# A change to a kernel

A Trainium2 kernel in Tile for eight cores. Each change is traced through the code before it is run; then its result is given, and at the end why.

## The inputs

From the reference program:

~~~python
kernel_name = 'mk_adj_preln_d2_adj_r2_e12f38'
~~~

The reference program's inputs, by name, type and shape, before any split over the cores:

~~~text
x: bfloat16 [10000, 128]
adj: bfloat16 [10000, 10000]
L0_gnn_item_feat: bfloat16 [10000, 128]
L0_gnn_W_item: bfloat16 [128, 128]
L0_gnn_b_item: bfloat16 [128]
L0_gnn_W_user: bfloat16 [128, 128]
L0_gnn_b_user: bfloat16 [128]
L1_gnn_gcn_w: bfloat16 [128, 128]
L1_gnn_gcn_b: bfloat16 [128]
L1_gnn_ln_g: bfloat16 [128]
L1_gnn_ln_b: bfloat16 [128]
L1_gnn_w_in: bfloat16 [128, 512]
L1_gnn_conv_w: bfloat16 [256, 4]
L1_gnn_conv_b: bfloat16 [256]
L1_gnn_w_xp: bfloat16 [256, 40]
L1_gnn_w_dt: bfloat16 [8, 256]
L1_gnn_b_dt: bfloat16 [256]
L1_gnn_A_log: bfloat16 [256, 16]
L1_gnn_D_skip: bfloat16 [256]
L1_gnn_w_out: bfloat16 [256, 128]
~~~

## The kernel

This version passes the check below.

~~~python
import numpy as np
import concourse.bass as bass
from concourse import mybir
BF = mybir.dt.bfloat16
F32 = mybir.dt.float32
ACT = mybir.ActivationFunctionType
ALU = mybir.AluOpType
GROUPS = [list(range(8))]
W = 1250
NCH = 10
START = [128 * k for k in range(9)] + [1122]
NSP = 28
EPS = 1e-5
PB = [(0, 448), (448, 448), (896, 354)]
CARRY = [7, 6, 3]
def input_shard_spec():
    c8 = ("core_a", "core_b", "hbm")
    return {"x": (c8, None), "L0_gnn_item_feat": (c8, None)}
def plan(nsp, h0=24.0, t_dma=12.0, lat=4.5):
    LD, TR, P1, P2 = 2.1, 1.78, 5.45, 1.07
    nb = 4 * NCH
    eng = {"PE": 12.0, "DVE": 14.0, "ACT": 14.0}
    done = {}
    out = []
    free = [(0.0, i) for i in range(nsp)]
    slot = {}
    ld_end = []
    dma = t_dma
    for b in range(4):
        dma += LD
        ld_end.append(dma)
    p2_left = [(i, m) for i in range(NCH) for m in range(5)]
    p2_cnt = [0] * NCH
    chains = {}
    nextb = 0
    nextp1 = 0
    pend = {"PE": [], "DVE": [], "ACT": []}
    CH = [("relu", "ACT", .3), ("xp", "PE", .2), ("st", "DVE", .3), ("rs", "ACT", .22), ("xc", "DVE", .27), ("mn", "ACT", .5)]
    GC = [("z2", "ACT", .3), ("g", "PE", .2), ("rr", "ACT", .3), ("stg", "DVE", .3), ("rsg", "ACT", .22), ("hn", "DVE", .2),
          ("tp", "PE", .1), ("ht", "ACT", .3)]
    XL = [("xs", "DVE", 3.4), ("xr", "ACT", .22), ("xn", "DVE", .1)] + [("xa%d" % k, "ACT", .6) for k in range(NCH)]
    def add(seq, idx, key, t):
        if idx < len(seq):
            nm, e, d = seq[idx]
            pend[e].append((t, nm, d, seq, idx, key))
        elif seq is CH:
            done["H1", key] = t + lat
        elif seq is XL:
            done["h0T"] = t
    add(XL, 0, 0, 22.0)
    while p2_left or any(pend.values()) or nextp1 < NCH:
        best = None
        for e in ("PE", "DVE", "ACT"):
            cand = []
            for it in pend[e]:
                cand.append((max(eng[e], it[0]), 0, it[0], ("p", it)))
            if e == "DVE" and nextb < nb:
                c, rb = divmod(nextb, 4)
                ok = True
                t = ld_end[nextb] + 2.0 if nextb < len(ld_end) else 1e9
                if rb == 0:
                    if len(free) >= 5:
                        t = max(t, sorted(free)[4][0])
                    else:
                        ok = False
                if ok:
                    cand.append((max(eng[e], t), 1, t, ("tr", c, rb)))
            if e == "PE":
                if nextp1 < NCH and ("tr", nextp1) in done:
                    t = max(done["tr", nextp1] + .2, h0)
                    cand.append((max(eng[e], t), 1, t, ("p1", nextp1)))
                for (i, m) in p2_left:
                    if ("p1", i) in done and ("H1", 2 * m) in done and ("H1", 2 * m + 1) in done:
                        t = max(done["H1", 2 * m], done["H1", 2 * m + 1], done["p1", i])
                        cand.append((max(eng[e], t), 2, (i, m), ("p2", i, m)))
            if cand:
                first = min(c[0] for c in cand)
                cand = [c for c in cand if c[0] <= first + 1e-9]
                cand.sort(key=lambda c: c[1])
                lo = [c for c in cand if c[1] == cand[0][1]]
                lo.sort(key=lambda c: c[2])
                pick = lo[0]
                if best is None or pick[0] < best[0]:
                    best = (pick[0], e, pick[3])
        t, e, job = best
        if job[0] == "p":
            it = job[1]
            pend[e].remove(it)
            eng[e] = t + it[2]
            out.append((t, it[1], it[5]))
            add(it[3], it[4] + 1, it[5], eng[e] + .3)
        elif job[0] == "tr":
            c, rb = job[1:]
            if rb == 0:
                free.sort()
                for m in range(5):
                    slot[c, m] = free.pop(0)[1]
            eng[e] = t + TR
            out.append((t, "tr", (c, rb)))
            nextb += 1
            if len(ld_end) < nb:
                dma = max(dma, eng[e]) + LD
                ld_end.append(dma)
            if rb == 3:
                done["tr", c] = eng[e]
        elif job[0] == "p1":
            c = job[1]
            eng[e] = t + P1
            out.append((t, "p1", c))
            done["p1", c] = eng[e]
            nextp1 += 1
            add(CH, 0, c, max(eng[e] + .2, done.get("h0T", 0)))
        else:
            i, m = job[1:]
            eng[e] = t + P2
            out.append((t, "p2", (i, m)))
            p2_left.remove((i, m))
            free.append((eng[e], slot[i, m]))
            p2_cnt[i] += 1
            if p2_cnt[i] == 5:
                add(GC, 0, i, eng[e] + .2)
    out.sort(key=lambda o: o[0])
    return out, slot
def kernel(tc, ins, outs):
    nc = tc.nc
    out = outs[0]
    adj = ins["adj"]
    pid = nc.partition_id()
    rowbase = nc.snap(pid * W)
    haloexpr = nc.s_assert_within(nc.snap((pid > 0) * (pid * W - 3)), 0, 8747)
    ident_d = nc.inline_tensor(np.eye(128, dtype=np.float32), name="ident_c")
    mk = np.zeros((8, 128, 16), np.float32)
    for c in range(8):
        mk[c, :, 0:8] = (np.arange(8) < c).astype(np.float32)[None, :]
        mk[c, :, 8] = 1.0 if c > 0 else 0.0
    mask_d = nc.inline_tensor(mk, name="mask_c")
    keep_cm = tc.sbuf_pool(name="keep", bufs=1, side="left")
    keep = keep_cm.__enter__()
    tp_cm = tc.sbuf_pool(name="tp", bufs=1, side="left", reuse_waits="tile")
    tpool = tp_cm.__enter__()
    st_cm = tc.sbuf_pool(name="st", bufs=1, side="right", reuse_waits="tile")
    stp = st_cm.__enter__()
    pm_cm = tc.psum_pool(name="pm", bufs=1, side="left")
    pm = pm_cm.__enter__()
    pa_cm = tc.psum_pool(name="pa", bufs=1, side="right", reuse_waits="tile")
    pa = pa_cm.__enter__()
    def misc(shape, dt, name):
        return pm.tile(shape, dt, name=name, tag="misc", bufs=3)
    def load(name, shape, ap, dt=BF, eng=None):
        t = keep.tile(shape, dt, name=name)
        (eng or nc.gpsimd).dma_start(t[:], ap)
        return t
    def chunked(t, src, eng):
        for two in range(2):
            sl = slice(64 * two, 64 * two + 64)
            eng.dma_start(t[sl, 0:9, :], src[0:1152, :].rearrange("(k m two) d -> two m k d", m=64, two=2)[two])
            eng.dma_start(t[sl, 9, :], src[1122:1250, :].rearrange("(m two) d -> two m d", two=2)[two])
    warm = keep.tile([128, 2], F32, name="warm")
    nc.vector.memset(warm[:, 0:1], 1.0)
    nc.scalar.activation(warm[:, 1:2], warm[:, 0:1], ACT.Abs_reciprocal_sqrt)
    identf = keep.tile([128, 128], F32, name="identf")
    nc.scalar.dma_start(identf[:], ident_d[:, :])
    item = stp.tile([128, NCH, 128], BF, name="item", tag="item")
    chunked(item, ins["L0_gnn_item_feat"], nc.sync)
    wi = load("wi", [128, 128], ins["L0_gnn_W_item"][:, :], eng=nc.scalar)
    bi = load("bi", [1, 128], ins["L0_gnn_b_item"][:].unsqueeze(0), eng=nc.scalar)
    xin = stp.tile([128, NCH, 128], BF, name="xin")
    wu = load("wu", [128, 128], ins["L0_gnn_W_user"][:, :], eng=nc.scalar)
    bu_b = load("bu_b", [128, 1], ins["L0_gnn_b_user"][:].rearrange("(p o) -> p o", o=1), eng=nc.scalar)
    bu = keep.tile([128, 1], F32, name="bu")
    nc.vector.tensor_copy(bu[:], bu_b[:])
    An = keep.tile([128, 2, 16], F32, name="An")
    def load_rows(raw, dst_r0, n, row):
        for a in range(4):
            nc.sync.dma_start(
                raw[32 * a + dst_r0: 32 * a + dst_r0 + n, :], adj[bass.ds(row, n), 2500 * a: 2500 * (a + 1)]
            )
    def load_block(c, rb):
        raw = stp.tile([128, 2500], BF, name="raw", tag="raw", bufs=4)
        r0 = START[c] + 32 * rb
        if c == 9 and rb == 0:
            load_rows(raw, 0, 3, haloexpr)
            load_rows(raw, 3, 29, rowbase + r0 + 3)
        else:
            load_rows(raw, 0, 32, rowbase + r0)
        return raw
    ident = keep.tile([128, 128], BF, name="ident")
    nc.vector.tensor_copy(ident[:], identf[:])
    ones = keep.tile([1, 512], BF, name="ones")
    nc.vector.memset(ones[:], 1.0)
    epst = keep.tile([128, 1], F32, name="epst")
    nc.vector.memset(epst[:], EPS)
    T = tpool.tile([128, NSP, 8, 128, 2], BF, name="T")
    H1 = tpool.tile([128, NCH, 2, 4, 128], BF, name="H1")
    H0 = stp.tile([128, NCH, 2, 4, 128], BF, name="H0")
    mine0 = stp.tile([128, NCH, 128], BF, name="mine0", tag="mine")
    x1 = keep.tile([128, NCH, 128], F32, name="x1")
    hT = keep.tile([128, 3 + W], BF, name="hT")
    p2 = [pa.tile([128, 4, 128], F32, name="p2_%d" % i) for i in range(3)]
    def transposed(src, name):
        ps = misc([128, 128], BF, name + "p")
        nc.tensor.transpose(ps[:], src, ident[:])
        return ps
    def rstd(mv, n, name):
        r = stp.tile([128, n], F32, name=name, tag="rstd%d" % n, bufs=3)
        nc.scalar.activation(r[:], mv, ACT.Abs_reciprocal_sqrt, bias=epst[:], scale=1.0)
        return r
    def stats(src, mv):
        st = stp.tile([128, 6], F32, name="bst", tag="bst", bufs=4)
        nc.vector.bn_stats(st[:], src)
        nc.vector.bn_aggr(mv, st[:])
    coll_cm = tc.collective(replica_groups=GROUPS, shared_outs=[H0[:], H1[:]], sems=NCH + 1)
    cc = coll_cm.__enter__()
    def send(dst, src, sem, pattern, **sizes):
        return cc.remote_dma_broadcast_einops(dst, src, remote_sem=sem, repeat=pattern, sizes=sizes or None)
    sched_cm = tc.manual_schedule(
        engines={mybir.EngineType.PE, mybir.EngineType.DVE, mybir.EngineType.Activation, mybir.EngineType.Pool}
    )
    sched_cm.__enter__()
    wiT = stp.tile([128, 128], BF, name="wiT")
    nc.vector.tensor_copy(wiT[:], transposed(wi[:], "wiT")[:])
    tot = 0
    for k0 in range(0, NCH, 4):
        n = min(4, NCH - k0)
        itp = misc([128, 4, 128], BF, "itp")
        itT = stp.tile([128, 4, 128], BF, name="itT", tag="itT", bufs=2)
        ps = misc([128, 4, 128], F32, "hps")
        for j in range(n):
            nc.tensor.transpose(itp[:, j, :], item[:, k0 + j, :], ident[:])
        nc.vector.tensor_copy(itT[:, 0:n, :], itp[:, 0:n, :])
        for j in range(n):
            nc.tensor.matmul(ps[:, j, :], itT[:, j, :], wiT[:], start=True, stop=False)
            nc.tensor.matmul(ps[:, j, :], ones[:, 0:128], bi[:], start=False, stop=True)
        nc.scalar.copy(mine0[:, k0:k0 + n, :], ps[:, 0:n, :])
        if k0 + n == NCH:
            nc.vector.memset(mine0[0:15, 9, :], 0.0)
            nc.vector.memset(mine0[64:79, 9, :], 0.0)
        for j in range(n):
            tot += send(H0[:, k0 + j].rearrange("p a b d -> p (a b) d"), mine0[:, k0 + j, :], cc.sems[NCH], "R (e q) d -> S (R q) e d", e=8, q=16)
    cc.wait_inc(cc.sems[NCH], tot, acquire=[H0[:]])
    mine1 = stp.tile([128, NCH, 128], BF, name="mine1", tag="mine")
    wuT = stp.tile([128, 128], BF, name="wuT")
    nc.vector.tensor_copy(wuT[:], transposed(wu[:], "wuT")[:])
    late = []
    def f32col(name, ap2d, shape, eng=None):
        raw = keep.tile(shape, BF, name=name + "_b")
        (eng or nc.gpsimd).dma_start(raw[:], ap2d)
        t = keep.tile(shape, F32, name=name)
        late.append((t, raw))
        return t
    mask = keep.tile([128, 16], F32, name="mask")
    nc.gpsimd.dma_start(mask[:], mask_d[bass.ds(pid, 1), :, :].rearrange("o p k -> (o p) k"))
    gw = load("gw", [128, 128], ins["L1_gnn_gcn_w"][:, :])
    gb = load("gb", [1, 128], ins["L1_gnn_gcn_b"][:].unsqueeze(0))
    lg = f32col("lg", ins["L1_gnn_ln_g"][:].rearrange("(p o) -> p o", o=1), [128, 1])
    lb = f32col("lb", ins["L1_gnn_ln_b"][:].rearrange("(p o) -> p o", o=1), [128, 1])
    cb = f32col("cb", ins["L1_gnn_conv_b"][:].rearrange("(s p) -> p s", p=128), [128, 2])
    bdt = f32col("bdt", ins["L1_gnn_b_dt"][:].rearrange("(s p) -> p s", p=128), [128, 2])
    Dk = f32col("Dk", ins["L1_gnn_D_skip"][:].rearrange("(s p) -> p s", p=128), [128, 2])
    Al = f32col("Al", ins["L1_gnn_A_log"][:, :].rearrange("(s p) n -> p s n", p=128), [128, 2, 16])
    w_in = load("w_in", [128, 512], ins["L1_gnn_w_in"][:, :])
    w_xp = load("w_xp", [128, 2, 40], ins["L1_gnn_w_xp"][:, :].rearrange("(s p) f -> p s f", p=128))
    w_dt = load("w_dt", [8, 256], ins["L1_gnn_w_dt"][:, :])
    w_out = load("w_out", [128, 2, 128], ins["L1_gnn_w_out"][:, :].rearrange("(s p) f -> p s f", p=128))
    cwb = stp.tile([128, 1024], BF, name="cwb")
    nc.gpsimd.dma_start(
        cwb[:], ins["L1_gnn_conv_w"][:, :].rearrange("c k -> (c k)").unsqueeze(0).to_broadcast([128, 1024])
    )
    wk = keep.tile([128, 4, 256], BF, name="wk")
    lbm = keep.tile([128, 2], F32, name="lbm")
    diagD = keep.tile([128, 2, 128], BF, name="diagD")
    def late_constants():
        for t, raw in late:
            nc.gpsimd.tensor_copy(t[:], raw[:])
        for k in range(4):
            nc.gpsimd.tensor_tensor(
                wk[:, k, :], w_in[:, 0:256], cwb[:].rearrange("p (c k) -> p k c", k=4)[:, k, :], op=ALU.mult
            )
        nc.gpsimd.tensor_tensor(lbm[:, 0:1], lg[:], mask[:, 8:9], op=ALU.mult)
        nc.gpsimd.tensor_tensor(lbm[:, 1:2], lb[:], mask[:, 8:9], op=ALU.mult)
        for s in range(2):
            nc.gpsimd.tensor_scalar(diagD[:, s, :], ident[:], Dk[:, s:s + 1], None, op0=ALU.mult)
        nc.scalar.activation(An[:], Al[:], ACT.Exp)
        nc.gpsimd.tensor_scalar(An[:], An[:], -1.0, None, op0=ALU.mult)
    order, slot = plan(NSP)
    st = {}
    mv0 = stp.tile([128, NCH, 2], F32, name="mv0")
    rs0 = stp.tile([128, NCH], F32, name="rs0")
    nm0 = stp.tile([128, NCH], F32, name="nm0")
    h0 = stp.tile([128, NCH, 128], BF, name="h0", tag="item")
    h0T = stp.tile([128, NCH, 128], BF, name="h0T")
    def do_xs(_):
        for k in range(NCH):
            stats(xin[:, k, :], mv0[:, k, :])
    def do_xr(_):
        nc.scalar.activation(rs0[:], mv0[:, :, 1], ACT.Abs_reciprocal_sqrt, bias=epst[:], scale=1.0)
    def do_xn(_):
        nc.vector.scalar_tensor_tensor(nm0[:], mv0[:, :, 0], -1.0, rs0[:], op0=ALU.mult, op1=ALU.mult)
    def do_xa(k):
        nc.scalar.activation(h0[:, k, :], xin[:, k, :], ACT.Relu, bias=nm0[:, k:k + 1], scale=rs0[:, k:k + 1])
        if k:
            do_xt(k - 1)
        if k == NCH - 1:
            do_xt(k)
    def do_xt(k):
        nc.scalar.copy(
            h0T[:, k, :].rearrange("p (m two) -> p two m", two=2),
            transposed(h0[:, k, :], "h0")[:].rearrange("p (two m) -> p two m", two=2),
        )
    raws = {}
    def do_tr(key):
        c, rb = key
        raw = raws.pop(key)
        nxt = 4 * c + rb + 4
        rf = raw[:].bitcast(F32).rearrange("p (R x) -> p R x", R=2)
        for m, j0, nt, s in [(0, 0, 8, 0), (1, 0, 8, 128), (2, 0, 8, 256), (3, 0, 8, 384), (4, 0, 4, 512), (4, 4, 4, 561)]:
            o = T[:, slot[c, m]].bitcast(F32).rearrange("p t i r -> p t (i r)")
            nc.vector.transpose(
                o[:, j0:j0 + nt, 32 * rb:32 * (rb + 1)],
                rf[:, :, s:s + 16 * nt].rearrange("p R (t q) -> p t R q", q=16),
            )
        if nxt < 4 * NCH:
            raws[divmod(nxt, 4)] = load_block(*divmod(nxt, 4))
    def do_p1(c):
        p1 = pa.tile([128, 128], F32, name="p1", tag="p1", bufs=2)
        for jc in range(NCH):
            for t in range(4):
                for par in range(2):
                    nc.tensor.matmul(
                        p1[:], H0[:, jc, par, t, :], T[:, slot[c, jc // 2], (jc % 2) * 4 + t, :, par],
                        start=(jc == 0 and t == 0 and par == 0), stop=False,
                    )
        st["p1", c] = p1
    def do_relu(c):
        p1 = st.pop(("p1", c))
        nc.tensor.matmul(p1[:], wuT[:], h0T[:, c, :], start=False, stop=True)
        rT = stp.tile([128, 128], BF, name="rT", tag="rT", bufs=2)
        nc.scalar.activation(
            rT[:].rearrange("p (two m) -> p m two", two=2), p1[:].rearrange("p (m two) -> p m two", two=2),
            ACT.Relu, bias=bu[:], scale=1.0,
        )
        st["rT", c] = rT
    def do_xp(c):
        xp = misc([128, 128], F32, "xp")
        nc.tensor.matmul(xp[:], st.pop(("rT", c))[:], ident[:], start=True, stop=False)
        nc.tensor.matmul(xp[:], ident[:], xin[:, c, :], start=False, stop=True)
        st["xp", c] = xp
    def do_st(c):
        mv = stp.tile([128, 2], F32, name="mv", tag="mv", bufs=4)
        stats(st["xp", c][:], mv[:])
        st["mv", c] = mv
    def do_rs(c):
        st["r", c] = rstd(st["mv", c][:, 1:2], 1, "rs1")
    def do_xc(c):
        xc = stp.tile([128, 128], F32, name="xc", tag="xc", bufs=2)
        nc.vector.tensor_scalar(xc[:], st["xp", c][:], st["mv", c][:, 0:1], 0.0, op0=ALU.subtract, op1=ALU.max)
        if c == 9:
            nc.vector.memset(xc[0:15, :], 0.0)
            nc.vector.memset(xc[64:79, :], 0.0)
        st["xc", c] = xc
    def do_mn(c):
        nc.scalar.activation(mine1[:, c, :], st["xc", c][:], ACT.Copy, scale=st["r", c][:])
        inc = send(H1[:, c].rearrange("p a b d -> p (a b) d"), mine1[:, c, :], cc.sems[c], "R (e q) d -> S (R q) e d", e=8, q=16)
        cc.wait_inc(cc.sems[c], inc, acquire=[H1[:, c]])
        nc.scalar.copy(x1[:, c, :], st["xp", c][:])
    def do_p2(key):
        ic, m = key
        sl = slot[ic, m]
        dst = p2[ic % 3][:, ic // 3, :]
        for jt in range(8):
            for par in range(2):
                nc.tensor.matmul(
                    dst, H1[:, 2 * m + jt // 4, par, jt % 4, :], T[:, sl, jt, :, par],
                    start=False, stop=(m == 4 and jt == 7 and par == 1), skip_group_check=True,
                )
    def do_z2(ic):
        z2 = stp.tile([128, 128], BF, name="z2", tag="z2", bufs=3)
        nc.scalar.copy(z2[:], p2[ic % 3][:, ic // 3, :])
        st["z2", ic] = z2
    def do_g(ic):
        g = misc([128, 128], F32, "g")
        nc.tensor.matmul(g[:], st["z2", ic][:], gw[:], start=True, stop=False)
        nc.tensor.matmul(g[:], ones[:, 0:128], gb[:], start=False, stop=True)
        st["g", ic] = g
    def do_rr(ic):
        rr = stp.tile([128, 128], F32, name="rr", tag="rr", bufs=3)
        nc.scalar.activation(rr[:], st["g", ic][:], ACT.Relu)
        st["rr", ic] = rr
    def do_stg(ic):
        mv = stp.tile([128, 2], F32, name="mvg", tag="mv", bufs=4)
        stats(st["rr", ic][:], mv[:])
        st["mvg", ic] = mv
    def do_rsg(ic):
        st["rg", ic] = rstd(st["mvg", ic][:, 1:2], 1, "rsg")
    def do_hn(ic):
        hn = stp.tile([128, 128], BF, name="hn", tag="hn", bufs=3)
        nc.vector.tensor_scalar(hn[:], st["rr", ic][:], st["mvg", ic][:, 0:1], st["rg", ic][:], op0=ALU.subtract, op1=ALU.mult)
        st["hn", ic] = hn
    def do_tp(ic):
        st["tp", ic] = transposed(st["hn", ic][:], "hn")
    def do_ht(ic):
        tp = st["tp", ic]
        lo = 0
        if ic == 9:
            nc.vector.tensor_scalar(hT[:, 0:3], tp[:, 0:3], lbm[:, 0:1], lbm[:, 1:2], op0=ALU.mult, op1=ALU.add)
            lo = 30
        r0 = 3 + START[ic]
        nc.scalar.activation(hT[:, r0 + lo:r0 + 128], tp[:, lo:128], ACT.Identity, bias=lb[:], scale=lg[:])
    for i in range(3):
        nc.vector.memset(p2[i][:], 0.0)
    steps = {k[3:]: f for k, f in list(locals().items()) if k.startswith("do_")}
    for b in range(4):
        raws[divmod(b, 4)] = load_block(*divmod(b, 4))
    chunked(xin, ins["x"], nc.scalar)
    lated = False
    for (_, nm, key) in order:
        if nm.startswith("xa"):
            do_xa(int(nm[2:]))
            continue
        steps[nm](key)
        if nm == "mn" and not lated:
            late_constants()
            lated = True
    sched_cm.__exit__(None, None, None)
    coll_cm.__exit__(None, None, None)
    pa_cm.__exit__(None, None, None)
    st_cm.__exit__(None, None, None)
    tp_cm.__exit__(None, None, None)
    pr_cm = tc.sbuf_pool(name="pr", bufs=1, side="right", reuse_waits="tile")
    pr = pr_cm.__enter__()
    sb_cm = tc.sbuf_pool(name="ph2", bufs=1, side="left", reuse_waits="tile")
    sb = sb_cm.__enter__()
    dr_cm = tc.tile_pool(name="dr", bufs=1, space=bass.MemoryType.DRAM)
    dr = dr_cm.__enter__()
    ps_cm = tc.psum_pool(name="ps", bufs=1, side="right", reuse_waits="tile")
    ps_ = ps_cm.__enter__()
    u = [pr.tile([128, W], BF, name="u%d" % s) for s in range(2)]
    sz = [pr.tile([128, W], BF, name="sz%d" % s) for s in range(2)]
    dt = [pr.tile([128, W], F32, name="dt%d" % s) for s in range(2)]
    S = [pr.tile([128, W], F32, name="S%d" % s) for s in range(2)]
    v = [pr.tile([128, W], BF, name="v%d" % s) for s in range(2)]
    dbc = pr.tile([40, W], BF, name="dbc")
    dbc_d = dr.tile([40, W], BF, name="dbc_d")
    onesf = pr.tile([128, 448], BF, name="onesf")
    nc.gpsimd.memset(onesf[:], 1.0)
    yp = ps_.tile([128, 2560], F32, name="yp")
    nc.vector.memset(yp[:, 1024:1536], 0.0)
    YT = [[(0, 512), (512, 512), (1024, 226)], [(0, 286), (286, 512), (798, 452)]]
    def mm():
        return misc([128, 512], F32, "mm")
    for (t0, n) in PB:
        for s in range(2):
            q = mm()
            for k in range(4):
                nc.tensor.matmul(q[:, 0:n], wk[:, k, s * 128:(s + 1) * 128], hT[:, t0 + k:t0 + k + n], start=(k == 0), stop=(k == 3))
            nc.scalar.activation(u[s][:, t0:t0 + n], q[:, 0:n], ACT.Silu, bias=cb[:, s:s + 1], scale=1.0)
        q = mm()
        for s in range(2):
            nc.tensor.matmul(q[0:40, 0:n], w_xp[:, s, :], u[s][:, t0:t0 + n], start=(s == 0), stop=(s == 1))
        nc.vector.tensor_copy(dbc[:, t0:t0 + n], q[0:40, 0:n])
        nc.sync.dma_start(dbc_d[:, t0:t0 + n], dbc[:, t0:t0 + n])
        for s in range(2):
            q = mm()
            nc.tensor.matmul(q[:, 0:n], w_in[:, 256 + s * 128:256 + (s + 1) * 128], hT[:, 3 + t0:3 + t0 + n], start=True, stop=True)
            nc.scalar.activation(sz[s][:, t0:t0 + n], q[:, 0:n], ACT.Silu)
        for s in range(2):
            q = mm()
            nc.tensor.matmul(q[:, 0:n], w_dt[:, s * 128:(s + 1) * 128], dbc[0:8, t0:t0 + n], start=True, stop=True)
            nc.scalar.activation(dt[s][:, t0:t0 + n], q[:, 0:n], ACT.Softplus, bias=bdt[:, s:s + 1], scale=1.0)
        for s in range(2):
            nc.vector.tensor_tensor(v[s][:, t0:t0 + n], dt[s][:, t0:t0 + n], u[s][:, t0:t0 + n], op=ALU.mult)
            nc.vector.tensor_tensor_scan(
                S[s][:, t0:t0 + n], onesf[:, 0:n], dt[s][:, t0:t0 + n],
                0.0 if t0 == 0 else S[s][:, t0 - 1:t0], op0=ALU.mult, op1=ALU.add,
            )
    for s in range(2):
        for (t0, n) in YT[s]:
            nc.tensor.matmul(
                yp[:, s * W + t0:s * W + t0 + n], diagD[:, s, :], u[s][:, t0:t0 + n],
                start=(n > 286), stop=False, skip_group_check=True,
            )
    def accum(s, lhsT, src, stop):
        for (t0, n) in YT[s]:
            nc.tensor.matmul(
                yp[:, s * W + t0:s * W + t0 + n], lhsT, src[:, t0:t0 + n],
                start=False, stop=stop, skip_group_check=True,
            )
    EC = {}
    st_all = [sb.tile([128, 8, 2 * g + 2], F32, name="st_all%d" % i) for i, g in enumerate(CARRY)]
    fa = sb.tile([128, NCH, 8, 128], BF, name="fa")
    coll_cm = tc.collective(
        replica_groups=GROUPS, shared_outs=[t[:] for t in st_all] + [fa[:]], sems=len(CARRY) + NCH
    )
    cc = coll_cm.__enter__()
    def carry(g, n0, GN):
        sa = st_all[g]
        hm = sb.tile([128, 2, GN, 8], F32, name="hm%d" % g)
        Pm = sb.tile([128, 2, GN, 8], F32, name="Pm%d" % g)
        Sm = sb.tile([128, 2, 8], F32, name="Sm%d" % g)
        hin = sb.tile([128, 2, GN, 8], F32, name="hin%d" % g)
        for s in range(2):
            nc.vector.tensor_tensor(Sm[:, s, :], sa[:, :, 2 * GN + s], mask[:, 0:8], op=ALU.mult)
            nc.vector.tensor_tensor(
                hm[:, s], sa[:, :, s * GN:(s + 1) * GN].rearrange("p k n -> p n k"),
                mask[:, 0:8].unsqueeze(1).to_broadcast([128, GN, 8]), op=ALU.mult,
            )
            nc.vector.tensor_tensor(
                Pm[:, s], Sm[:, s, :].unsqueeze(1).to_broadcast([128, GN, 8]),
                An[:, s, n0:n0 + GN].unsqueeze(2).to_broadcast([128, GN, 8]), op=ALU.mult,
            )
        nc.scalar.activation(Pm[:], Pm[:], ACT.Exp)
        nc.vector.memset(Pm[:, :, :, 0:1], 0.0)
        fl = "p s n k -> p (s n k)"
        nc.vector.tensor_tensor_scan(
            hin[:].rearrange(fl), Pm[:].rearrange(fl), hm[:].rearrange(fl), 0.0, op0=ALU.mult, op1=ALU.add
        )
        for j in range(GN):
            n_ = n0 + j
            for s in range(2):
                dg = sb.tile([128, 128], BF, name="dg", tag="dg", bufs=4)
                nc.vector.tensor_scalar(dg[:], ident[:], hin[:, s, j, 7:8], None, op0=ALU.mult)
                accum(s, dg[:], EC[n_, s], n_ == 15)
    waiting = None
    n_ = 0
    for g, GN in enumerate(CARRY):
        n0 = n_
        st_out = sb.tile([128, 2 * GN + 2], F32, name="st_out%d" % g)
        for s in range(2):
            nc.vector.tensor_copy(st_out[:, 2 * GN + s:2 * GN + s + 1], S[s][:, W - 1:W])
        for j in range(GN):
            Bb = sb.tile([128, W], BF, name="Bb", tag="Bb", bufs=2)
            nc.sync.dma_start(Bb[:], dbc_d[8 + n_:9 + n_, :].to_broadcast([128, W]))
            Cb = sb.tile([128, W], BF, name="Cb", tag="Cb", bufs=3)
            nc.sync.dma_start(Cb[:], dbc_d[24 + n_:25 + n_, :].to_broadcast([128, W]))
            for s in range(2):
                a = sb.tile([128, W], F32, name="a", tag="a", bufs=2)
                nc.scalar.activation(a[:], dt[s][:], ACT.Exp, scale=An[:, s, n_:n_ + 1])
                b = sb.tile([128, W], BF, name="b", tag="b", bufs=2)
                nc.vector.tensor_tensor(b[:], v[s][:], Bb[:], op=ALU.mult)
                h = sb.tile([128, W], BF, name="h", tag="h", bufs=2)
                nc.vector.tensor_tensor_scan(h[:], a[:], b[:], 0.0, op0=ALU.mult, op1=ALU.add)
                nc.gpsimd.tensor_copy(st_out[:, s * GN + j:s * GN + j + 1], h[:, W - 1:W])
                hc = sb.tile([128, W], BF, name="hc", tag="hc", bufs=3)
                nc.vector.tensor_tensor(hc[:], h[:], Cb[:], op=ALU.mult)
                accum(s, ident[:], hc, False)
                e = sb.tile([128, W], BF, name="e", tag="e", bufs=2)
                nc.scalar.activation(e[:], S[s][:], ACT.Exp, scale=An[:, s, n_:n_ + 1])
                ec = sb.tile([128, W], BF, name="ec", tag="ec%d_%d" % (n_, s), bufs=1)
                nc.gpsimd.tensor_tensor(ec[:], e[:], Cb[:], op=ALU.mult)
                EC[n_, s] = ec
            n_ += 1
            if waiting and j == 2:
                carry(*waiting)
                waiting = None
        inc = send(st_all[g][:], st_out[:], cc.sems[g], "R p f -> S p R f")
        cc.wait_inc(cc.sems[g], inc, acquire=[st_all[g][:]])
        if waiting:
            carry(*waiting)
        waiting = (g, n0, GN)
    carry(*waiting)
    ysb = [sb.tile([128, W], BF, name="ysb%d" % s, tag="ec0_%d" % s) for s in range(2)]
    for s in range(2):
        for (t0, n) in YT[s]:
            nc.vector.tensor_tensor(ysb[s][:, t0:t0 + n], yp[:, s * W + t0:s * W + t0 + n], sz[s][:, t0:t0 + n], op=ALU.mult)
    for c in range(NCH):
        o = mm()
        for two in range(2):
            for s in range(2):
                nc.tensor.matmul(
                    o[64 * two:64 * two + 64, 0:128],
                    ysb[s][:, START[c]:START[c] + 128].rearrange("p (m two) -> p two m", two=2)[:, two, :],
                    w_out[:, s, :], start=(s == 0), stop=(s == 1),
                )
        fo = sb.tile([128, 128], BF, name="fo%d" % c)
        nc.vector.tensor_tensor(fo[:], o[:, 0:128], x1[:, c, :], op=ALU.add)
        sem = cc.sems[len(CARRY) + c]
        inc = send(fa[:, c], fo[:], sem, "R p f -> S p R f")
        cc.wait_inc(sem, inc, acquire=[fa[:, c]])
    for c in range(NCH):
        lo = 15 if c == 9 else 0
        dst = out[:, :].rearrange("(R w) d -> w R d", R=8)[START[c]:START[c] + 128].rearrange("(m two) R d -> two m R d", two=2)
        for two in range(2):
            nc.sync.dma_start(dst[two, lo:64], fa[64 * two + lo:64 * two + 64, c])
    coll_cm.__exit__(None, None, None)
    ps_cm.__exit__(None, None, None)
    dr_cm.__exit__(None, None, None)
    sb_cm.__exit__(None, None, None)
    pr_cm.__exit__(None, None, None)
    pm_cm.__exit__(None, None, None)
    keep_cm.__exit__(None, None, None)
~~~

## The check

Each version is built for the chip and then run in the instruction-level simulator with its race detector on. The run must end, and the outputs must be finite and agree with the reference within bounds. A version can fail by a data race, a semaphore race, a deadlock, NaN or inf, wrong values, a read of memory that it has not written, or a refusal by the build. The simulator fills memory that was never written with NaN and refuses most reads of bytes that still belong to an earlier tile. Tile gives a tile its slot at its first write; tiles of one tag take their slots in the order in which the code first writes them, while other ready work may be reordered; a deadlock over slots is found when the kernel is built.

## Change 1, to the kernel above

~~~diff
--- before.py
+++ after.py
@@ -16,10 +16,10 @@
 def input_shard_spec():
     c8 = ("core_a", "core_b", "hbm")
     return {"x": (c8, None), "L0_gnn_item_feat": (c8, None)}
-def plan(nsp, h0=24.0, t_dma=12.0, lat=4.5):
+def plan(nsp, h0=27.0, t_dma=19.0, lat=4.5):
     LD, TR, P1, P2 = 2.1, 1.78, 5.45, 1.07
     nb = 4 * NCH
-    eng = {"PE": 12.0, "DVE": 14.0, "ACT": 14.0}
+    eng = {"PE": 22.0, "DVE": 21.0, "ACT": 22.0}
     done = {}
     out = []
     free = [(0.0, i) for i in range(nsp)]
@@ -38,7 +38,7 @@
     CH = [("relu", "ACT", .3), ("xp", "PE", .2), ("st", "DVE", .3), ("rs", "ACT", .22), ("xc", "DVE", .27), ("mn", "ACT", .5)]
     GC = [("z2", "ACT", .3), ("g", "PE", .2), ("rr", "ACT", .3), ("stg", "DVE", .3), ("rsg", "ACT", .22), ("hn", "DVE", .2),
           ("tp", "PE", .1), ("ht", "ACT", .3)]
-    XL = [("xs", "DVE", 3.4), ("xr", "ACT", .22), ("xn", "DVE", .1)] + [("xa%d" % k, "ACT", .6) for k in range(NCH)]
+    XL = [("xs", "DVE", 3.4), ("xr", "ACT", .22), ("xn", "DVE", .1), ("xa", "ACT", 4.0), ("xt", "PE", 1.2), ("xd", "ACT", 1.8)]
     def add(seq, idx, key, t):
         if idx < len(seq):
             nm, e, d = seq[idx]
@@ -47,7 +47,7 @@
             done["H1", key] = t + lat
         elif seq is XL:
             done["h0T"] = t
-    add(XL, 0, 0, 22.0)
+    add(XL, 0, 0, t_dma + 4 * LD + 4.0)
     while p2_left or any(pend.values()) or nextp1 < NCH:
         best = None
         for e in ("PE", "DVE", "ACT"):
@@ -197,6 +197,8 @@
     x1 = keep.tile([128, NCH, 128], F32, name="x1")
     hT = keep.tile([128, 3 + W], BF, name="hT")
     p2 = [pa.tile([128, 4, 128], F32, name="p2_%d" % i) for i in range(3)]
+    for i in range(3):
+        nc.vector.memset(p2[i][:], 0.0)
     def transposed(src, name):
         ps = misc([128, 128], BF, name + "p")
         nc.tensor.transpose(ps[:], src, ident[:])
@@ -242,30 +244,33 @@
     wuT = stp.tile([128, 128], BF, name="wuT")
     nc.vector.tensor_copy(wuT[:], transposed(wu[:], "wuT")[:])
     late = []
-    def f32col(name, ap2d, shape, eng=None):
+    defer = []
+    def later(name, shape, ap):
+        t = keep.tile(shape, BF, name=name)
+        defer.append((t[:], ap))
+        return t
+    def f32col(name, ap2d, shape):
         raw = keep.tile(shape, BF, name=name + "_b")
-        (eng or nc.gpsimd).dma_start(raw[:], ap2d)
+        defer.append((raw[:], ap2d))
         t = keep.tile(shape, F32, name=name)
         late.append((t, raw))
         return t
     mask = keep.tile([128, 16], F32, name="mask")
-    nc.gpsimd.dma_start(mask[:], mask_d[bass.ds(pid, 1), :, :].rearrange("o p k -> (o p) k"))
-    gw = load("gw", [128, 128], ins["L1_gnn_gcn_w"][:, :])
-    gb = load("gb", [1, 128], ins["L1_gnn_gcn_b"][:].unsqueeze(0))
+    defer.append((mask[:], mask_d[bass.ds(pid, 1), :, :].rearrange("o p k -> (o p) k")))
+    gw = later("gw", [128, 128], ins["L1_gnn_gcn_w"][:, :])
+    gb = later("gb", [1, 128], ins["L1_gnn_gcn_b"][:].unsqueeze(0))
     lg = f32col("lg", ins["L1_gnn_ln_g"][:].rearrange("(p o) -> p o", o=1), [128, 1])
     lb = f32col("lb", ins["L1_gnn_ln_b"][:].rearrange("(p o) -> p o", o=1), [128, 1])
     cb = f32col("cb", ins["L1_gnn_conv_b"][:].rearrange("(s p) -> p s", p=128), [128, 2])
     bdt = f32col("bdt", ins["L1_gnn_b_dt"][:].rearrange("(s p) -> p s", p=128), [128, 2])
     Dk = f32col("Dk", ins["L1_gnn_D_skip"][:].rearrange("(s p) -> p s", p=128), [128, 2])
     Al = f32col("Al", ins["L1_gnn_A_log"][:, :].rearrange("(s p) n -> p s n", p=128), [128, 2, 16])
-    w_in = load("w_in", [128, 512], ins["L1_gnn_w_in"][:, :])
-    w_xp = load("w_xp", [128, 2, 40], ins["L1_gnn_w_xp"][:, :].rearrange("(s p) f -> p s f", p=128))
-    w_dt = load("w_dt", [8, 256], ins["L1_gnn_w_dt"][:, :])
-    w_out = load("w_out", [128, 2, 128], ins["L1_gnn_w_out"][:, :].rearrange("(s p) f -> p s f", p=128))
+    w_in = later("w_in", [128, 512], ins["L1_gnn_w_in"][:, :])
+    w_xp = later("w_xp", [128, 2, 40], ins["L1_gnn_w_xp"][:, :].rearrange("(s p) f -> p s f", p=128))
+    w_dt = later("w_dt", [8, 256], ins["L1_gnn_w_dt"][:, :])
+    w_out = later("w_out", [128, 2, 128], ins["L1_gnn_w_out"][:, :].rearrange("(s p) f -> p s f", p=128))
     cwb = stp.tile([128, 1024], BF, name="cwb")
-    nc.gpsimd.dma_start(
-        cwb[:], ins["L1_gnn_conv_w"][:, :].rearrange("c k -> (c k)").unsqueeze(0).to_broadcast([128, 1024])
-    )
+    defer.append((cwb[:], ins["L1_gnn_conv_w"][:, :].rearrange("c k -> (c k)").unsqueeze(0).to_broadcast([128, 1024])))
     wk = keep.tile([128, 4, 256], BF, name="wk")
     lbm = keep.tile([128, 2], F32, name="lbm")
     diagD = keep.tile([128, 2, 128], BF, name="diagD")
@@ -296,17 +301,22 @@
         nc.scalar.activation(rs0[:], mv0[:, :, 1], ACT.Abs_reciprocal_sqrt, bias=epst[:], scale=1.0)
     def do_xn(_):
         nc.vector.scalar_tensor_tensor(nm0[:], mv0[:, :, 0], -1.0, rs0[:], op0=ALU.mult, op1=ALU.mult)
-    def do_xa(k):
-        nc.scalar.activation(h0[:, k, :], xin[:, k, :], ACT.Relu, bias=nm0[:, k:k + 1], scale=rs0[:, k:k + 1])
-        if k:
-            do_xt(k - 1)
-        if k == NCH - 1:
-            do_xt(k)
-    def do_xt(k):
-        nc.scalar.copy(
-            h0T[:, k, :].rearrange("p (m two) -> p two m", two=2),
-            transposed(h0[:, k, :], "h0")[:].rearrange("p (two m) -> p two m", two=2),
-        )
+    def do_xa(_):
+        for k in range(NCH):
+            nc.scalar.activation(h0[:, k, :], xin[:, k, :], ACT.Relu, bias=nm0[:, k:k + 1], scale=rs0[:, k:k + 1])
+    def do_xt(_):
+        st["xt"] = []
+        for k0 in range(0, NCH, 5):
+            tp = misc([128, 5, 128], BF, "h0p")
+            for k in range(5):
+                nc.tensor.transpose(tp[:, k, :], h0[:, k0 + k, :], ident[:])
+            st["xt"].append(tp)
+    def do_xd(_):
+        for i, tp in enumerate(st["xt"]):
+            nc.scalar.copy(
+                h0T[:, 5 * i:5 * i + 5, :].rearrange("p k (m two) -> p k two m", two=2),
+                tp[:].rearrange("p k (two m) -> p k two m", two=2),
+            )
     raws = {}
     def do_tr(key):
         c, rb = key
@@ -406,21 +416,17 @@
             lo = 30
         r0 = 3 + START[ic]
         nc.scalar.activation(hT[:, r0 + lo:r0 + 128], tp[:, lo:128], ACT.Identity, bias=lb[:], scale=lg[:])
-    for i in range(3):
-        nc.vector.memset(p2[i][:], 0.0)
     steps = {k[3:]: f for k, f in list(locals().items()) if k.startswith("do_")}
     for b in range(4):
         raws[divmod(b, 4)] = load_block(*divmod(b, 4))
-    chunked(xin, ins["x"], nc.scalar)
-    lated = False
+    chunked(xin, ins["x"], nc.sync)
     for (_, nm, key) in order:
-        if nm.startswith("xa"):
-            do_xa(int(nm[2:]))
-            continue
         steps[nm](key)
-        if nm == "mn" and not lated:
+        if (nm, key) == ("mn", 0):
+            for dst, src in defer:
+                nc.gpsimd.dma_start(dst, src)
+        if (nm, key) == ("mn", 2):
             late_constants()
-            lated = True
     sched_cm.__exit__(None, None, None)
     coll_cm.__exit__(None, None, None)
     pa_cm.__exit__(None, None, None)
~~~

### Trace

1. Hunks in diff order.
 - `plan`: defaults `h0=27.0, t_dma=19.0`, and engine start times 22/21/22. This alters the emission order.
 - `XL`: ten `xa%d` entries become one `xa` (4.0), `xt` on PE (1.2) and `xd` on ACT (1.8). Its start is `t_dma + 4 * LD + 4.0`.
 - The `p2` memsets move up, ahead of the collective and the manual schedule.
 - Pool-queue constant loads go to the list `defer`, issued at `("mn", 0)`. `late_constants` moves to `("mn", 2)`.
 - `do_xa`, `do_xt` and `do_xd` are rewritten. `h0p` is a `misc` tile [128,5,128] BF, taken twice. `h0T` is written five chunks at a time.
 - The `xin` load moves to the sync queue, after the four `load_block` calls.

2. Size and banks of `h0p`. 5 x 128 x 2 = 1280 bytes, within one 2 KiB bank. Banks: misc 3, p2 3, p1 2, so 8, as before. Each transpose writes 128 unit-step bf16 elements starting at a multiple of 256 bytes, so every pair is an aligned word. A transpose clears bits in its bank but not data, by the Trainium skill's PSUM page, so the five transposes do not damage each other.

3. `xd` operands. `h0T[:, 5*i:5*i+5, :]` viewed as p k two m has shape [128,5,2,64], and the source view has the same shape. ACT may read bf16 from PSUM, and the output is in SBUF. Legal.

4. The moved p2 memsets. Are they still before the first `do_p2`? They are now traced before everything in the schedule, and the `p2` matmuls use `start=False` on zeroed data. No other tile uses those banks in this phase. This closes.

5. Deferred loads. First readers: `gw` and `gb` in `do_g`, which the plan adds only when `p2_cnt[i] == 5`; that needs `("H1", 8)` and `("H1", 9)`, so every `mn` precedes it. `late_constants` at mn 2 reads the raw columns, `cwb` and `mask`, filled at mn 0. `lb`, `lg` and `lbm` are read in `do_ht`, later still. `w_in`, `w_xp`, `w_dt` and `w_out` are read after the schedule. `load` for `wi`, `bi`, `wu` stays immediate. Closed by the (mn,0) < (mn,2) < g ordering, provided chunk order holds; p1 runs in increasing c, so it does.

6. `xin` on sync: `chunked(xin, ins["x"], nc.sync)` is traced before the `order` loop, so `xs`, `xa` and `xp` all have an earlier writer.

7. Who writes `h0T` before the first `relu`? `do_relu(c)` has `nc.tensor.matmul(p1[:], wuT[:], h0T[:, c, :], ...)`. The only writer is now `do_xd`. In the plan, CH is added when p1 is picked: `add(CH, 0, c, max(eng[e] + .2, done.get("h0T", 0)))`. The default 0 applies if `h0T` is not done at that moment. So the plan must be run.

8. Loads: `ld_end` = 21.1, 23.2, 25.3, 27.4. DVE transposes: (0,0) at 23.1 to 24.88, (0,1) at 25.2 to 26.98, (0,2) at 27.3 to 29.08, (0,3) at 29.4 to 31.18. `ld_end` grows by 29.5, 31.6, 33.7, 35.8. `done["tr",0]` = 31.18. XL starts at 19 + 8.4 + 4 = 31.4.

9. p1(0) candidate: max(31.18 + .2, 27) = 31.38, picked before `xs` at 31.4. At that pick `done` has no `"h0T"`, so relu(0) is pended on ACT at 36.83 + .2 = 37.03.

10. XL: `xs` 31.4 to 34.8 on DVE. tr(1,0) 34.8 to 36.58. `xr` on ACT 35.1 to 35.32. `xn` is ready at 35.62 but DVE is busy, so 36.58 to 36.68. `xa` is ready at 36.98 and ACT is free, so it is picked there (relu could start only at 37.03) and runs to 40.98.

11. Next on ACT: relu(0) starts at 40.98. `xt` is ready at 41.28 on PE. PE's other candidate, p1(1), waits for tr(1,3): (1,1) 36.68 to 38.46, (1,2) to 40.24, (1,3) to 42.02, hence 42.22. So relu(0) is emitted at 40.98, `xt` at 41.28 to 42.48, and `xd` is ready at 42.78. xp(0), ready at 41.58, goes at 42.48. `out.sort` by start keeps: xa, relu 0, xt, xp 0, xd.

12. Does some other line order relu(0) after `xd`? The main loop calls `steps[nm](key)` in exactly that order, and PE and ACT are under `tc.manual_schedule`. Dependencies come from accesses traced so far, so the `h0T[:, 0, :]` read in relu(0) has no earlier write to wait for. `xd` comes later and would at most wait for this read. PE issues the `wuT` matmul ahead of the `h0` transposes.

13. Was the old order covered? Old XL started at 22: `xs` 22.08 to 25.48, `xn` ended 27.36, `xa0` at 27.66, `xa1` at 28.56, and `do_xa(1)` called `do_xt(0)`. p1(0) ran 27.46 to 32.91, with relu(0) about 33.1. So chunk 0 of `h0T` had been written per chunk before its reader, even with the 0 default. The single late `xd` removes that cover.

14. Misc rotation between `xt` and `xd`: two `h0p` tiles plus xp(0) make three live tiles, equal to `bufs=3`; `st`(0) and later steps come after. No cycle is seen before `xd`.

15. Forecast. The certain fault is relu(0) consuming `h0T` chunk 0 before any instruction has written it; the tile has not even had a first write. NaN in `p1` would only be the consequence, and how exactly a read of a slotless tile is reported is not in the printed lines. The first fault met should be a read of memory never written. Other changed places close.

Verdict before the run: it reads memory that it has not written, or goes out of bounds (chance of passing: 4 in 100).

### Result

The version read memory that it had not written, or went out of bounds.

~~~text
concourse.bass_interp.WorkerFailure: Worker process crashed during simulation: 1 (exit code 1), 2 (exit code 1), 3 (exit code 1), 4 (exit code 1), 5 (exit code 1), 6 (exit code 1), 7 (exit code 1), 8 (exit code 1)
Worker 1 raised RuntimeError: Attempt to read data for sbuf tensor h0T_320 (id: 58) accessed memory that's uninitialized
(The other workers' errors are in this exception's `raised`, and on stderr.)
~~~

## Trying a fix

Steps 7 to 12 already found this: worker 1's message names `h0T_320` as uninitialized because `done.get("h0T", 0)` lets `relu` 0 be emitted at 40.98, before the only writer `do_xd` at 42.78. The plan must hold CH until XL has ended; merely enlarging a start time would leave the default 0.

~~~diff
--- before.py
+++ after.py
@@ -32,5 +32,5 @@
     p2_left = [(i, m) for i in range(NCH) for m in range(5)]
     p2_cnt = [0] * NCH
-    chains = {}
+    held = []
     nextb = 0
     nextp1 = 0
@@ -48,4 +48,6 @@
         elif seq is XL:
             done["h0T"] = t
+            for c0, t0 in held:
+                add(CH, 0, c0, max(t0, t))
     add(XL, 0, 0, t_dma + 4 * LD + 4.0)
     while p2_left or any(pend.values()) or nextp1 < NCH:
@@ -110,5 +112,8 @@
             done["p1", c] = eng[e]
             nextp1 += 1
-            add(CH, 0, c, max(eng[e] + .2, done.get("h0T", 0)))
+            if "h0T" in done:
+                add(CH, 0, c, max(eng[e] + .2, done["h0T"]))
+            else:
+                held.append((c, eng[e] + .2))
         else:
             i, m = job[1:]
~~~

Every `relu` now starts at or after the end of `xd`, so all of `h0T` has a writer traced first. Recounted, `xd` runs from 42.78 to 44.58 with only the two `h0p` tiles live, and `relu` 0 follows at 44.88. `p1` 0 and 1 fill their two slots, and `p1` 2 comes near 49.3, after both have been read. The remaining risk is a rotation of `misc` or T slots further on, where the order was not recounted to the end. Chance of passing: 85 in 100.

The patched version passed the check.

The run confirms that the held chains cure the fault: each `relu` is now emitted after `xd`. It also shows that the slot rotation further on, left open in the forecast, holds under the check; the patched version was not run on a chip. The patch gives up the early place of `relu` 0 at 40.98, and with it that of the steps of chain 0 behind it: in the plan `xp` 0 moves from 42.48 to 47.93, behind `p1` 1. It adds no order between parts of `h0T` beyond what the single `xd` step brings. No other place needs mending.

## Why change 1 failed

In this kernel a read can depend only on writes traced before it, and the loop calls `steps[nm](key)` in the order of `plan`. The default 0 for `h0T` also stands in the passing kernel. There each `do_xa(k)` from k = 1 on also wrote chunk k - 1, which protected chunk 0.

A chip would be harmed: nothing in the code puts chunk 0 into those bytes before PE reads them, so whatever SBUF held enters `p1`.

The trace in hindsight. The forecast was right. Step 9 decided it, and steps 10 and 11 carried it to the emission order. Their values, and step 13's old times of 27.66 and 28.56, hold on a recount.

Two details are false, and neither changes the forecast. Step 13 gives about 33.1 for relu(0), which is when it becomes ready; ACT is busy with `xa6` until 33.66, so it is emitted then, still after chunk 0 is written. Step 5 says that `w_in` is read after the schedule, but `late_constants` already reads `w_in[:, 0:256]` at `("mn", 2)`; that is still after its load at `("mn", 0)`, so the place closes all the same.

Step 12 rested on `tc.manual_schedule` keeping the traced order, whose code is not printed. The message fits it, and so does the pass of the patched version, which changes only the planned order. Step 15 left the form of the report open, and the result settles it as an uninitialized read. The same pass bears out step 15's last sentence, that the other changed places close.

To carry over. When per-chunk writes are merged into one late step and a hand-made planner sets the emission order, rerun the planner and check that every consumer is emitted after the new writer. Look closely at `done.get(..., 0)` defaults, which drop the dependency when the producer has not yet been planned.
